# A change to a kernel

A Trainium2 kernel in Tile. Each change is traced through the code before it is run; then its result is given, and at the end why.

## The inputs

From the reference program:

~~~python
kernel_name = 'mk_gnn_preln_d1_gnn_r8_57709c'
_drawn_inputs = setup_inputs
def setup_inputs(seed: int=0):
    np.random.seed(seed)
    _w = jnp.asarray
    def _rec_inputs():
        import jax
        import jax.numpy as jnp
        _gk = jax.random.key(seed)
        x = -0.0003713 + 1 * jax.random.normal(jax.random.fold_in(_gk, 1), (12500, 128), jnp.float32)
        src = jax.random.randint(jax.random.fold_in(_gk, 2), (200000,), 0, 12500, jnp.int32)
        dst = jax.random.randint(jax.random.fold_in(_gk, 3), (200000,), 0, 12500, jnp.int32)
        _o = jnp.argsort(dst, stable=True)
        src = src[_o]
        dst = dst[_o]
        return (x, src, dst)
    x, src, dst = _rec_inputs()
    def _L0_gnn_setup():
        import jax, jax.numpy as jnp
        import numpy as np
        N, E, D, H = (12500, 75000, 128, 512)
        key = jax.random.key(seed)
        ks = jax.random.split(key, 9)
        s = 0.05
        return {'z': jax.random.normal(ks[0], (N, D), dtype=jnp.float32), 'edge_index': jax.random.randint(ks[1], (2, E), 0, N, dtype=jnp.int64), 'Wg': jax.random.normal(ks[2], (D, D), dtype=jnp.float32) * s, 'Ws': jax.random.normal(ks[3], (D, D), dtype=jnp.float32) * s, 'bg': jnp.zeros((D,), dtype=jnp.float32), 'W1': jax.random.normal(ks[4], (D, H), dtype=jnp.float32) * s, 'b1': jnp.zeros((H,), dtype=jnp.float32), 'W2': jax.random.normal(ks[5], (H, H), dtype=jnp.float32) * s, 'b2': jnp.zeros((H,), dtype=jnp.float32), 'W3': jax.random.normal(ks[6], (H, D), dtype=jnp.float32) * s, 'b3': jnp.zeros((D,), dtype=jnp.float32)}
    _L0_gnn_all = _L0_gnn_setup()
    _L0_gnn_in = {k: v for k, v in _L0_gnn_all.items() if k in ('Wg', 'Ws', 'bg', 'W1', 'b1', 'W2', 'b2', 'W3', 'b3')}
    del _L0_gnn_all
    return {'x': x, 'src': src, 'dst': dst, 'L0_gnn_Wg': _L0_gnn_in['Wg'], 'L0_gnn_Ws': _L0_gnn_in['Ws'], 'L0_gnn_bg': _L0_gnn_in['bg'], 'L0_gnn_W1': _L0_gnn_in['W1'], 'L0_gnn_b1': _L0_gnn_in['b1'], 'L0_gnn_W2': _L0_gnn_in['W2'], 'L0_gnn_b2': _L0_gnn_in['b2'], 'L0_gnn_W3': _L0_gnn_in['W3'], 'L0_gnn_b3': _L0_gnn_in['b3']}
def setup_inputs(seed=0):
    import zlib
    import numpy as np
    out = dict(_drawn_inputs(seed))
    spreads = {'L0_gnn_bg': (0.0, 0.1),
     'L0_gnn_b1': (0.0, 0.1),
     'L0_gnn_b2': (0.0, 0.1),
     'L0_gnn_b3': (0.0, 0.1)}
    factors = {}
    for name, (base, spread) in spreads.items():
        noise = np.random.default_rng([zlib.crc32(name.encode()), seed]).standard_normal(out[name].shape)
        drawn = base * np.exp(spread * noise) if base else spread * noise
        out[name] = jnp.asarray(drawn.astype(out[name].dtype))
    for name, factor in factors.items():
        out[name] = (out[name] * factor).astype(out[name].dtype)
    return out
~~~

## The kernel

This version passes the check below. Parts that the changes do not touch are left out, as marked.

~~~python
from contextlib import ExitStack
import concourse.bass as bass
import concourse.tile as tile
from concourse import mybir
from concourse._compat import with_exitstack
F32 = mybir.dt.float32
BF16 = mybir.dt.bfloat16
I32 = mybir.dt.int32
U8 = mybir.dt.uint8
AF = mybir.ActivationFunctionType
ALU = mybir.AluOpType
AX = mybir.AxisListType
PSUM = bass.MemoryType.PSUM
P = 128
# ... lines 15 to 32 stand in the diff
def windowed(ctx, tc, x, src, dst, Wg, Ws, bg, W1, b1, W2, b2, W3, b3, out, flag):
    nc = tc.nc
    N, D = x.shape
    (E,) = src.shape
    H = W1.shape[1]
    HM = H // P
    NT = -(-N // P)
    NP = NT * P
    ROW = CPR * P
    NROW = -(-E // ROW)
# ... lines 43 to 63 stand in the diff
        n += w
    blocks.append((n, N - n))
    assert 0 < N - n <= P
# ... lines 67 to 77 stand in the diff
    for t, a in ((rsrc, src), (rdst, dst)):
# ... lines 79 to 131 stand in the diff
            nc.vector.memset(r, pad)
            even = FULL // 16 * 16
            for s0, s1 in ((0, even), (even, FULL)):
                if s1 > s0:
                    nc.scalar.dma_start(r[s0:s1, :], a[s0 * ROW : s1 * ROW].rearrange("(p e) -> p e", e=ROW))
            nc.scalar.dma_start(r[FULL : FULL + 1, :REST], a[FULL * ROW : E].rearrange("(p e) -> p e", p=1))
            rf = sp.tile([NROW, ROW], F32, name="idx_f")
            nc.vector.tensor_copy(rf, r)
            for q0 in range(0, CPR, 4):
# ... lines 141 to 155 stand in the diff
            whole = min(N - t0 * P, k * P) // P
            rest = min(N - t0 * P, k * P) - whole * P
            if rest:
                nc.vector.memset(xt[:, whole, :], 0.0)
            nc.sync.dma_start(xt[:, :whole, :], x[t0 * P : (t0 + whole) * P, :].rearrange("(t p) d -> p t d", p=P))
# ... lines 161 to 189 stand in the diff
    nc.scalar.dma_start(ws, Ws)
    w1 = const.tile([P, H], F32, name="w1")
    nc.scalar.dma_start(w1, W1)
    w2 = const.tile([P, HM, H], F32, name="w2")
    nc.scalar.dma_start(w2, W2.rearrange("(k p) f -> p k f", p=P))
    w3 = const.tile([P, HM, D], F32, name="w3")
    nc.scalar.dma_start(w3, W3.rearrange("(k p) f -> p k f", p=P))
# ... lines 197 to 205 left out
    total = const.tile([1, len(blocks)], F32, name="total")
    ed = ctx.enter_context(tc.tile_pool(name="ed", bufs=3))
    ml = ctx.enter_context(tc.tile_pool(name="ml", bufs=2))
    rows_t, ohs, acc = {}, {}, {}
    class pe:
        def matmul(*a, **k):
            tc.keep_in_program_order(nc.tensor.matmul(*a, **k))
        def transpose(*a, **k):
            tc.keep_in_program_order(nc.tensor.transpose(*a, **k))
    def flat(t):
# ... lines 216 to 225 stand in the diff
    class act:
        def activation(*a, **k):
# ... lines 228 to 367 stand in the diff
        n = blocks[b][1]
        return n, 4 * (n / 2400 + 0.003), 0.5 + n / 1200
    def wide(b):
        return (P, 2) if blocks[b][1] <= P else (BLK, 1)
    def mean(b):
        n, mm, hop = costs(b)
        yield 0, 0
        mTs[b] = ml.tile([P, BLK], F32, name="mT")
        merged(b, mTs[b])
    def part0(b):
        n, mm, hop = costs(b)
        s, off = divmod(blocks[b][0], BLK)
        yield mm, 0
        p0 = flat(ps_m.tile([P, 4, P], F32, name="pm"))
# ... lines 382 to 388 stand in the diff
        size, bufs = wide(b)
        h0, h1s[b] = h0s.pop(b), ml.tile([P, HM, size], F32, name=f"h1_{size}", bufs=bufs)
        for m in range(HM):
            if spread and m > 1:
                yield 0, 0
            yield mm, hop if m == 0 else 0
            p1 = flat(ps_m.tile([P, 4, P], F32, name="pm"))
            pe.matmul(p1[:, :n], w1[:, m * P : (m + 1) * P], h0[:, :n], start=True, stop=True)
            act.activation(h1s[b][:, m, :n], p1[:, :n], AF.Tanh, bias=b1c[:, m : m + 1])
    def part2(b):
        n, mm, hop = costs(b)
        size, bufs = wide(b)
        if n == BLK:
            own_part(b)
        h1, h2s[b] = h1s.pop(b), ml.tile([P, HM, size], F32, name=f"h2_{size}", bufs=bufs)
        for m in range(HM):
            p2 = flat(ps_m.tile([P, 4, P], F32, name="pm"))
# ... lines 406 to 410 left out
            act.activation(h2s[b][:, m, :n], p2[:, :n], AF.Tanh, bias=b2c[:, m : m + 1])
    def part3(b):
        n, mm, hop = costs(b)
        h2 = h2s.pop(b)
        p3 = flat(ps_m.tile([P, 4, P], F32, name="pm"))
# ... lines 416 to 418 left out
        h3s[b] = ml.tile([P, BLK], F32, name="h3", bufs=1)
        act.activation(h3s[b][:, :n], p3[:, :n], AF.Identity, bias=b3c)
    def part4(b):
        n0, (n, mm, hop) = blocks[b][0], costs(b)
        k, whole = -(-n // P), n // P
        rest = n - whole * P
        xb, h3 = xss.pop(b), h3s.pop(b)
        yield k * 0.225, hop
        po = ps_t.tile([P, BLK // P, P], F32, name="pt")
        for t in range(k):
            r = min(P, n - t * P)
            pe.transpose(po[:r, t, :], h3[:, t * P : t * P + r], ident)
        o = ml.tile([P, BLK // P, D], F32, name="o")
        if whole:
            nc.vector.tensor_tensor(o[:, :whole], po[:, :whole], xb[:, :whole], op=ALU.add)
            stores.append((at, out[n0 : n0 + whole * P, :].rearrange("(t p) d -> p t d", p=P), o[:, :whole, :]))
        if rest:
            nc.vector.tensor_tensor(o[:rest, whole], po[:rest, whole], xb[:rest, whole], op=ALU.add)
            stores.append((at, out[n0 + whole * P : n0 + n, :], o[:rest, whole, :]))
# ... lines 438 to 447 stand in the diff
            )
        return one_by_one(
            *of(older, part3), *of(prev, part2), *of(older, part4), *of(prev, part3, part4),
            part(mean, b), part(part0, b), part(part1, b, False), *of(b, part2, part3, part4),
# ... lines 452 to 460 stand in the diff
    def soonest():
        two = work[: 2 if len(work) > 1 and work[1][3] < work[0][3] and work[0][4] else 1]
        return min(two, key=lambda w: max(w[2], now), default=None)
    def go_on(w):
        nonlocal now
        if w:
            now = max(now, w[2]) + w[1]
            w[1:4] = *next(w[0], (None, 0)), w[3] + 1
            w[2] += now
            if w[1] is None:
# ... lines 471 to 498 stand in the diff
        if c >= QUICK:
# ... lines 500 to 518 stand in the diff
        if c == QUICK:
            for b, (_, n) in enumerate(blocks):
                if n < BLK:
                    own_part(b)
    while soonest():
        go_on(soonest())
        store(NCH)
    seen = const.tile([1, 1], F32, name="seen")
    nc.vector.tensor_reduce(seen, total, AX.X, ALU.add)
    nc.vector.tensor_scalar(flag, seen, float(E), None, op0=ALU.not_equal)
def general(ctx, tc, x, src, dst, Wg, Ws, bg, W1, b1, W2, b2, W3, b3, out):
    nc = tc.nc
    N, D = x.shape
    (E,) = src.shape
    H = W1.shape[1]
    HM = H // P
    assert D == P and H % P == 0
    NT = -(-N // P)
    NP = NT * P
    TAIL = N - (NT - 1) * P
    NR = NP + P
    ROW = CPR * P
    NROW = -(-E // ROW)
    FULL = E // ROW
    REST = E - FULL * ROW
    NGROUP = -(-E // (NCOPY * P))
    assert NROW <= P and NT <= P and TAIL < P and REST
    dram = ctx.enter_context(tc.tile_pool(name="g_dram", bufs=1, space=bass.MemoryType.DRAM))
    const = ctx.enter_context(tc.tile_pool(name="g_const", bufs=1))
    keep = ctx.enter_context(tc.tile_pool(name="g_keep", bufs=1))
    htab = dram.tile([NP, D], F32, name="htab")
    agg = [dram.tile([NR, D], F32, name=f"agg{j}") for j in range(NCOPY)]
    jp = const.tile([P, P], I32, name="jp")
    nc.gpsimd.iota(jp, pattern=[[1, P]], base=0, channel_multiplier=-1)
    ident = const.tile([P, P], F32, name="ident")
    nc.vector.tensor_scalar(ident, jp, 0.0, None, op0=ALU.is_equal)
    before = const.tile([P, P], F32, name="before")
    nc.vector.tensor_scalar(before, jp, 0.0, None, op0=ALU.is_lt)
    lane_i = const.tile([P, P], I32, name="lane_i")
    nc.gpsimd.iota(lane_i, pattern=[[1, P]], base=0, channel_multiplier=0)
    lane = const.tile([P, P], BF16, name="lane")
    nc.vector.tensor_copy(lane, lane_i)
    spare_i = const.tile([P, 1], I32, name="spare_i")
    nc.gpsimd.iota(spare_i, pattern=[[1, 1]], base=NP, channel_multiplier=1)
    spare = const.tile([P, 1], F32, name="spare")
    nc.vector.tensor_copy(spare, spare_i)
    eps = const.tile([P, 1], F32, name="eps")
    nc.vector.memset(eps, EPS)
    pieces = [(t, min(GPIECE, NT - t)) for t in range(0, NT, GPIECE)]
    xs = []
    for i, (t0, nt) in enumerate(pieces):
        xt = keep.tile([P, nt, D], F32, name=f"x{i}")
        rows = min(N - t0 * P, nt * P)
        whole = rows // P
        if rows < nt * P:
            nc.vector.memset(xt[:, whole, :], 0.0)
        nc.sync.dma_start(xt[:, :whole, :], x[t0 * P : (t0 + whole) * P, :].rearrange("(t p) d -> p t d", p=P))
        if rows < nt * P:
            nc.sync.dma_start(xt[:TAIL, whole, :], x[(t0 + whole) * P : N, :])
        xs.append(xt)
    cols_pool = tc.tile_pool(name="g_cols", bufs=1)
    cols = cols_pool.__enter__()
    setup = tc.tile_pool(name="g_setup", bufs=1)
    sp = setup.__enter__()
    raw = {}
    for name, a, pad in (("src", src, 0), ("dst", dst, N)):
        r = sp.tile([NROW, ROW], I32, name=f"{name}_raw")
        nc.vector.memset(r, pad)
        even = FULL // 16 * 16
        for lo, hi in ((0, even), (even, FULL)):
            if hi > lo:
                nc.scalar.dma_start(r[lo:hi, :], a[lo * ROW : hi * ROW].rearrange("(p e) -> p e", e=ROW))
        nc.scalar.dma_start(r[FULL : FULL + 1, :REST], a[FULL * ROW : E].rearrange("(p e) -> p e", p=1))
        raw[name] = r
    wg = const.tile([P, D], F32, name="wg")
    nc.scalar.dma_start(wg, Wg)
    ws = const.tile([P, D], F32, name="ws")
    nc.scalar.dma_start(ws, Ws)
    w1 = const.tile([P, H], F32, name="w1")
    nc.scalar.dma_start(w1, W1)
    w2 = const.tile([P, HM, H], F32, name="w2")
    nc.scalar.dma_start(w2, W2.rearrange("(k p) f -> p k f", p=P))
    w3 = const.tile([P, HM, D], F32, name="w3")
# ... lines 602 to 609 left out
    b3r = const.tile([P, D], F32, name="b3r")
    nc.scalar.dma_start(b3r, bass.AP(tensor=b3.tensor, offset=b3.offset, ap=[[0, P], [1, D]]))
    ZC = NR * D // P // 9
    zero = sp.tile([P, ZC], F32, name="zero")
    nc.gpsimd.memset(zero, 0.0)
    for j in range(NCOPY):
        flat = agg[j].rearrange("(p r) d -> p (r d)", p=P)
        nc.sync.dma_start(
            flat.rearrange("p (i c) -> p i c", c=ZC), zero[:, None, :].to_broadcast([P, 9, ZC])
        )
    NCOL = NROW * CPR
    dcol = cols.tile([P, NROW, CPR], F32, name="dcol")
    scol = cols.tile([P, NROW, CPR], I32, name="scol")
    ps_tr = tc.tile_pool(name="g_ps_tr", bufs=2, space=PSUM)
    pst = ps_tr.__enter__()
    for name, col in (("src", scol), ("dst", dcol)):
        rf = sp.tile([NROW, ROW], F32, name=f"{name}_f", tag="rf")
        nc.vector.tensor_copy(rf, raw[name])
        for q0 in range(0, CPR, 4):
            p = pst.tile([P, 4, P], F32, name="tr")
            for q in range(4):
                nc.tensor.transpose(p[:, q, :NROW], rf[:, (q0 + q) * P : (q0 + q + 1) * P], ident[:NROW, :NROW])
            nc.vector.tensor_copy(col[:, :, q0 : q0 + 4], p[:, :, :NROW].rearrange("p q r -> p r q"))
    dcol = dcol.rearrange("p r q -> p (r q)")
    scol = scol.rearrange("p r q -> p (r q)")
# ... lines 635 to 646 left out
    hT = []
    with tc.tile_pool(name="g_ln", bufs=2) as ln:
        for i, (t0, nt) in enumerate(pieces):
            st = ln.tile([P, GPIECE, 6], F32, name="st")
            mv = ln.tile([P, GPIECE, 2], F32, name="mv")
# ... lines 652 to 654 left out
            rstd = ln.tile([P, GPIECE], F32, name="rstd")
            shift = ln.tile([P, GPIECE], F32, name="shift")
# ... lines 657 to 681 left out
    G = NCOPY
    with (
        tc.tile_pool(name="g_ed", bufs=2) as ed,
        tc.tile_pool(name="g_ed_in", bufs=GAHEAD + 1) as ed_in,
        tc.tile_pool(name="g_ps_b", bufs=2, space=PSUM) as ps_b,
        tc.tile_pool(name="g_ps_s", bufs=2, space=PSUM) as ps_s,
        tc.tile_pool(name="g_ps_d", bufs=1, space=PSUM) as ps_d,
    ):
        deg = ps_d.tile([P, NT], F32, name="deg")
        def gather(g):
            rows = ed_in.tile([P, G, D], F32, name="rows")
            for j in range(G):
                c = g * G + j
                nc.gpsimd.indirect_dma_start(
                    out=rows[:, j, :], out_offset=None, in_=htab,
                    in_offset=bass.IndirectOffsetOnAxis(ap=scol[:, c : c + 1], axis=0),
                )
            return rows
        def add(g, rows):
            cs = slice(g * G, (g + 1) * G)
            across = ps_b.tile([P, G, P], F32, name="across")
            for j in range(G):
                c = g * G + j
                nc.tensor.transpose(across[:, j, :], dcol[:, c : c + 1].to_broadcast([P, P]), ident)
            same = ed.tile([P, G, P], F32, name="same")
            nc.vector.tensor_tensor(
                same, across, dcol[:, cs][:, :, None].to_broadcast([P, G, P]), op=ALU.is_equal
            )
            dup = ed.tile([P, G, P], F32, name="dup")
            nc.vector.tensor_tensor(dup, same, before[:, None, :].to_broadcast([P, G, P]), op=ALU.mult)
            cnt = ed.tile([P, G], F32, name="cnt")
            nc.vector.tensor_reduce(cnt, dup, AX.X, ALU.add)
            off = ed.tile([P, G], F32, name="off")
            nc.vector.scalar_tensor_tensor(off, cnt, 0.0, to_spare[:, cs], op0=ALU.is_gt, op1=ALU.mult)
            idx = ed.tile([P, G], I32, name="idx", bufs=4)
            nc.vector.tensor_tensor(idx, off, dcol[:, cs], op=ALU.add)
            sums = ps_s.tile([P, G, D], F32, name="sums")
            for j in range(G):
                nc.tensor.matmul(sums[:, j, :], same[:, j, :], rows[:, j, :], start=True, stop=True)
            sums_sb = ed.tile([P, G, D], F32, name="sums_sb", bufs=4)
            nc.scalar.copy(sums_sb, sums)
            for j in range(G):
                nc.gpsimd.indirect_dma_start(
                    out=agg[j], out_offset=bass.IndirectOffsetOnAxis(ap=idx[:, j : j + 1], axis=0),
                    in_=sums_sb[:, j, :], in_offset=None, compute_op=ALU.add,
                )
            low = ed.tile([P, G, P], BF16, name="low")
            nc.vector.tensor_tensor(
                low, dlow[:, cs][:, :, None].to_broadcast([P, G, P]),
                lane[:, None, :].to_broadcast([P, G, P]), op=ALU.is_equal,
            )
            high = ed.tile([P, G, NT], BF16, name="high")
            nc.vector.tensor_tensor(
                high, dhigh[:, cs][:, :, None].to_broadcast([P, G, NT]),
                lane[:, None, :NT].to_broadcast([P, G, NT]), op=ALU.is_equal,
            )
            for j in range(G):
                nc.tensor.matmul(
                    deg, low[:, j, :], high[:, j, :],
                    start=(g == 0 and j == 0), stop=(g == NGROUP - 1 and j == G - 1),
                )
# ... lines 743 to 747 left out
        nc.vector.tensor_scalar(rdeg, deg, 1.0, None, op0=ALU.max)
        nc.vector.reciprocal(rdeg, rdeg)
    cols_pool.__exit__(None, None, None)
    with (
        tc.tile_pool(name="g_ml_in", bufs=3) as ml_in,
        tc.tile_pool(name="g_ml", bufs=2) as ml,
        tc.tile_pool(name="g_ps_t", bufs=2, space=PSUM) as ps_t,
        tc.tile_pool(name="g_ps_m", bufs=4, space=PSUM) as ps_m,
        tc.tile_pool(name="g_ps_o", bufs=2, space=PSUM) as ps_o,
    ):
        for t0 in range(0, NT, 4):
# ... lines 759 to 761 left out
            parts = ml_in.tile([P, NCOPY, 4, D], F32, name="parts")
# ... lines 763 to 775 left out
            pt = ps_t.tile([P, 4, P], F32, name="pt")
            for t in range(k):
                nc.tensor.transpose(pt[:, t, :], mean[:, t, :], ident)
            mT = ml.tile([P, 4 * P], F32, name="mT")
            nc.vector.tensor_copy(mT[:, :n], pt[:, :k, :].rearrange("p t n -> p (t n)"))
            p0 = ps_m.tile([P, 4 * P], F32, name="pm")
            nc.tensor.matmul(p0[:, :n], ws, hT[i][:, a * P : a * P + n], start=True, stop=False)
            nc.tensor.matmul(p0[:, :n], wg, mT[:, :n], start=False, stop=True)
            h0 = ml.tile([P, 4 * P], F32, name="h0")
            nc.scalar.activation(h0[:, :n], p0[:, :n], AF.Relu, bias=bgc)
            h1 = ml.tile([P, HM, 4 * P], F32, name="h1")
            for m in range(HM):
                p1 = ps_m.tile([P, 4 * P], F32, name="pm")
# ... lines 789 to 792 left out
                p2 = ps_m.tile([P, 4 * P], F32, name="pm")
# ... lines 794 to 817 left out
    keep = ctx.enter_context(tc.tile_pool(name="flags", bufs=1))
# ... lines 819 to 830 left out
def kernel(**inputs):
# ... lines 832 to 838 left out
    for name in _INS:
        a = _np.ascontiguousarray(inputs[name])
        arrays[f"in_{name}_dram"] = a
        args.append(nc.dram_tensor(f"in_{name}_dram", a.shape, _mybir.dt.from_np(a.dtype), kind="ExternalInput").ap())
    for i, (shape, dtype) in enumerate(_OUTS):
        dt = _mybir.dt.from_np(_np.dtype(dtype))
        args.append(nc.dram_tensor(f"out_{i}_dram", shape, dt, kind="ExternalOutput").ap())
# ... lines 846 to 850 left out
~~~

## The check

Each version is built for the chip and then run in the instruction-level simulator with its race detector on. The run must end, and the outputs must be finite and agree with the reference within bounds. A version can fail by a data race, a semaphore race, a deadlock, NaN or inf, wrong values, a read of memory that it has not written, or a refusal by the build. The simulator fills memory that was never written with NaN and refuses most reads of bytes that still belong to an earlier tile. Tile gives a tile its slot at its first write; tiles of one tag take their slots in the order in which the code first writes them, while other ready work may be reordered; a deadlock over slots is found when the kernel is built.

## Change 1, to the kernel above

~~~diff
--- before.py
+++ after.py
@@ -15,18 +15,19 @@
 EPS = 1e-5
 CPR = 16
 BLK = 512
-PIECE = 14
+PIECE = 16
+QUAD = 4
 GRP = 8
-NRAW = 10
+KMAX = 13
+NRAW = 11
 RAW0 = 256
 STEP = 40
 AHEAD = 40
 LATE = 12
-LEAD = 16
+LEAD = 6
 QUICK = 1312
-WINDOWS = ((0, 144), (1496, 88), (1536, 56), (1552, 40))
-W_RAW = 160
-W_MAX = max(W_RAW, *(w for _, w in WINDOWS))
+MARGINS = ((0, 68), (1496, 40), (1536, 24), (1552, 16))
+LAST = (6, 4, 3)
 NCOPY = 4
 GPIECE = 16
 GAHEAD = 3
@@ -43,21 +44,37 @@
     FULL = E // ROW
     REST = E - FULL * ROW
     NCH = -(-E // P)
-    LAST = E - (NCH - 1) * P
     NCOL = NROW * CPR
     RAW1 = RAW0 + NRAW * STEP
+    SPLIT = 3 * D
     per = N * P // E
-    assert D == P and H % P == 0 and per * E == N * P and RAW0 % GRP == STEP % GRP == 0
-    assert all(c % GRP == 0 for c, _ in WINDOWS) and RAW1 <= WINDOWS[1][0]
+    assert D == P and H % P == 0 and per * E == N * P
+    def reach_of(k):
+        return per * k + 2 * per
+    W_MAX = reach_of(KMAX)
+    PLACE = W_MAX + 2 * MARGINS[0][1]
+    assert W_MAX <= P and 2 * PLACE <= BLK
+    groups = []
+    def cut(c0, c1):
+        groups.extend((c, min(KMAX, c1 - c), None) for c in range(c0, c1, KMAX))
+    cut(0, RAW0)
+    for u in range(NRAW):
+        groups.append((RAW0 + u * STEP, GRP, u))
+        if u < NRAW - 1:
+            cut(RAW0 + u * STEP + GRP, RAW0 + (u + 1) * STEP)
+    cut(RAW0 + (NRAW - 1) * STEP + GRP, NCH - sum(LAST))
+    for k in LAST:
+        groups.append((groups[-1][0] + groups[-1][1], k, None))
+    assert groups[-1][0] + groups[-1][1] == NCH
+    group_of = {c: g for g, (c0, k, _) in enumerate(groups) for c in range(c0, c0 + k)}
+    ends = {c0 + k - 1: g for g, (c0, k, _) in enumerate(groups)}
     def raw(c):
-        return RAW0 <= c < RAW1 and (c - RAW0) % STEP < GRP
-    def first(w, span=per):
-        return (span - w) // 2
-    def window(c):
-        if raw(c):
-            return per * (c - c % GRP) + first(W_RAW, per * GRP), W_RAW
-        w = [w for c0, w in WINDOWS if c0 <= c][-1]
-        return per * c + first(w), w
+        return groups[group_of[c]][2] is not None
+    def span(g):
+        c0, k, _ = groups[g]
+        m = [m for c, m in MARGINS if c <= c0][-1]
+        lo = max(per * c0 - m, 0)
+        return lo, min(per * c0 + m + reach_of(k), N)
     blocks, n = [], 0
     for w in [BLK] * (N // BLK - 1) + [BLK // 2] + [P] * 2 + [P - 16]:
         blocks.append((n, w))
@@ -67,11 +84,10 @@
     dram = ctx.enter_context(tc.tile_pool(name="dram", bufs=1, space=bass.MemoryType.DRAM))
     const = ctx.enter_context(tc.tile_pool(name="const", bufs=1))
     raws = ctx.enter_context(tc.tile_pool(name="raws", bufs=1))
-    rows_in = ctx.enter_context(tc.tile_pool(name="rows_in", bufs=AHEAD))
     ps_c = ctx.enter_context(tc.tile_pool(name="ps_c", bufs=1, space=PSUM))
-    ps_a = ctx.enter_context(tc.tile_pool(name="ps_a", bufs=2, space=PSUM))
+    ps_g = ctx.enter_context(tc.tile_pool(name="ps_g", bufs=2, space=PSUM))
+    ps_p = ctx.enter_context(tc.tile_pool(name="ps_p", bufs=1, space=PSUM))
     ps_m = ctx.enter_context(tc.tile_pool(name="ps_m", bufs=3, space=PSUM))
-    ps_b = ctx.enter_context(tc.tile_pool(name="ps_b", bufs=1, space=PSUM))
     ps_t = ctx.enter_context(tc.tile_pool(name="ps_t", bufs=1, space=PSUM))
     rsrc = const.tile([P, NRAW, GRP], I32, name="rsrc")
     rdst = const.tile([P, NRAW, GRP], I32, name="rdst")
@@ -79,53 +95,54 @@
         a = a[RAW0 * P : RAW1 * P].rearrange("(u e) -> u e", u=NRAW)[:, : GRP * P]
         for u0, u1 in ((0, 1), (1, NRAW)):
             nc.sync.dma_start(t[:, u0:u1], a[u0:u1].rearrange("u (p k) -> p u k", p=P))
-    jp = const.tile([P, P], I32, name="jp")
-    nc.gpsimd.iota(jp, pattern=[[1, P]], base=0, channel_multiplier=-1)
+    jp = const.tile([P, PLACE], I32, name="jp")
+    nc.gpsimd.iota(jp, pattern=[[1, PLACE]], base=0, channel_multiplier=-1)
     lane_i = const.tile([P, W_MAX], I32, name="lane_i")
     nc.gpsimd.iota(lane_i, pattern=[[1, W_MAX]], base=0, channel_multiplier=0)
-    row_i = const.tile([P, NROW], I32, name="row_i")
-    nc.gpsimd.iota(row_i, pattern=[[per * CPR, NROW]], base=0, channel_multiplier=0)
-    q_i = const.tile([P, CPR], I32, name="q_i")
-    nc.gpsimd.iota(q_i, pattern=[[per, CPR]], base=first(WINDOWS[0][1]), channel_multiplier=0)
     raw_rows = []
     for g in range(NRAW):
-        t = raws.tile([P, GRP, D], F32, name=f"raw{g}")
+        t = raws.tile([P, GRP, D + 2], F32, name=f"raw{g}")
         for j in range(GRP):
             nc.gpsimd.indirect_dma_start(
-                out=t[:, j, :], out_offset=None, in_=x,
+                out=t[:, j, :D], out_offset=None, in_=x,
                 in_offset=bass.IndirectOffsetOnAxis(ap=rsrc[:, g, j : j + 1], axis=0),
             )
         raw_rows.append(t)
     ident = const.tile([P, P], F32, name="ident")
-    nc.vector.tensor_scalar(ident, jp, 0.0, None, op0=ALU.is_equal)
-    ones = const.tile([P, P], BF16, name="ones")
-    nc.vector.memset(ones, 1.0)
+    nc.vector.tensor_scalar(ident, jp[:, :P], 0.0, None, op0=ALU.is_equal)
     eps = const.tile([P, 1], F32, name="eps")
     nc.vector.memset(eps, EPS)
+    top = const.tile([P, P], F32, name="top")
+    nc.vector.memset(top, 0.0)
+    nc.vector.memset(top[:1, :], 1.0)
     shared = ps_c.tile([P, BLK], F32, name="shared")
-    lane, row_f = shared[:, :W_MAX], shared[:, W_MAX : W_MAX + NROW]
-    stats_raw = shared[:, BLK - 2 * NRAW * GRP :].rearrange("p (s c) -> p s c", s=2)
-    assert W_MAX + NROW + 2 * NRAW * GRP <= BLK
+    lane, shift_lane = shared[:, :W_MAX], shared[:, W_MAX : W_MAX + PLACE]
     nc.vector.tensor_copy(lane, lane_i)
-    htab = dram.tile([NP, D], F32, name="htab")
+    nc.vector.tensor_copy(shift_lane, jp)
+    NROWS = AHEAD // GRP + 1
+    rows_bufs = [const.tile([P, GRP, SPLIT + 2], BF16, name=f"rows{i}") for i in range(NROWS)]
+    for t in rows_bufs:
+        nc.vector.memset(t[:, :, SPLIT:], 1.0)
+    for t in raw_rows:
+        nc.vector.memset(t[:, :, D:], 1.0)
+    htab = dram.tile([NP, SPLIT], BF16, name="htab")
     scol = const.tile([P, NCOL], I32, name="scol")
-    dloc = const.tile([P, NCOL], F32, name="dloc")
-    def spread(f, k):
-        return f[:, :, None].to_broadcast([P, k, D])
-    def centre(pool, xt, k, stats, bufs=2):
-        nc.vector.tensor_reduce(stats[:, 0], xt, AX.X, ALU.add)
-        nc.vector.scalar_tensor_tensor(xt, spread(stats[:, 0], k), -1.0 / D, xt, op0=ALU.mult, op1=ALU.add)
-        sq = pool.tile([P, k, D], F32, name=f"sq{k}", bufs=bufs)
-        if bufs > 1:
-            nc.scalar.activation(sq, xt, AF.Square)
-        else:
-            nc.vector.tensor_tensor(sq, xt, xt, op=ALU.mult)
-        nc.vector.tensor_reduce(stats[:, 1], sq, AX.X, ALU.add)
-    def factors(stats):
-        nc.scalar.activation(stats[:, 1], stats[:, 1], AF.Sqrt, bias=eps, scale=1.0 / D)
-        nc.vector.reciprocal(stats[:, 1], stats[:, 1])
-    def scale(h, xt, k, stats):
-        nc.vector.scalar_tensor_tensor(h, xt, 0.0, spread(stats[:, 1], k), op0=ALU.max, op1=ALU.mult)
+    dcol = const.tile([P, NCOL], F32, name="dcol")
+    firsts = const.tile([P, len(groups)], F32, name="firsts")
+    rstd = const.tile([P, NT], F32, name="rstd")
+    shift = const.tile([P, NT], F32, name="shift")
+    rstd_r = const.tile([P, NRAW * GRP], F32, name="rstd_r")
+    shift_r = const.tile([P, NRAW * GRP], F32, name="shift_r")
+    mv_r = const.tile([P, NRAW * GRP, 2], F32, name="mv_r")
+    def moments(pool, xt, k, mv):
+        st = pool.tile([P, PIECE, 6], F32, name="st")
+        for t in range(k):
+            nc.vector.bn_stats(st[:, t, :], xt[:, t, :D])
+            nc.vector.bn_aggr(mv[:, t, :], st[:, t, :])
+    def factors(mv, scale, off):
+        nc.scalar.activation(scale, mv[:, :, 1], AF.Sqrt, bias=eps)
+        nc.vector.reciprocal(scale, scale)
+        nc.vector.scalar_tensor_tensor(off, mv[:, :, 0], -1.0, scale, op0=ALU.mult, op1=ALU.mult)
     with tc.tile_pool(name="setup", bufs=1) as sp, tc.tile_pool(name="ln", bufs=2) as ln:
         def indices(name, a, pad, keep):
             r = sp.tile([NROW, ROW], I32, name="idx_raw")
@@ -141,15 +158,14 @@
                 p = ps_m.tile([P, 4, P], F32, name="pm")
                 for q in range(4):
                     nc.tensor.transpose(p[:, q, :NROW], rf[:, (q0 + q) * P : (q0 + q + 1) * P], ident[:NROW, :NROW])
-                keep(q0, p[:, :, :NROW].rearrange("p q r -> p r q"))
-        def by_row(t):
-            return t.rearrange("p (r q) -> p r q", q=CPR)
-        def keep_src(q0, p):
-            nc.vector.tensor_copy(by_row(scol)[:, :, q0 : q0 + 4], p)
-        def keep_dst(q0, p):
-            nc.vector.tensor_tensor(
-                by_row(dloc)[:, :, q0 : q0 + 4], p, by_row(low)[:, :, q0 : q0 + 4], op=ALU.subtract
-            )
+                to = keep.rearrange("p (r q) -> p r q", q=CPR)[:, :, q0 : q0 + 4]
+                nc.vector.tensor_copy(to, p[:, :, :NROW].rearrange("p q r -> p r q"))
+        banks = 0
+        def bank():
+            nonlocal banks
+            pool, name = ((ps_g, "grp"), (ps_p, "scr"), (ps_g, "grp"), (ps_t, "pt"))[banks % 4]
+            banks += 1
+            return pool.tile([P, QUAD, P], F32, name=name)
         pieces = [(0, 4), (4, PIECE - 4)] + [(t, min(PIECE, NT - t)) for t in range(PIECE, NT, PIECE)]
         for i, (t0, k) in enumerate(pieces):
             xt = ln.tile([P, PIECE, D], F32, name="xt", bufs=3)
@@ -161,29 +177,48 @@
             if rest:
                 nc.sync.dma_start(xt[:rest, whole, :], x[(t0 + whole) * P : N, :])
             if i == 1:
-                indices("src", src, 0, keep_src)
-            stats = ps_a.tile([P, BLK], F32, name="agg")[:, : 2 * k].rearrange("p (s t) -> p s t", s=2)
-            xt = xt[:, :k]
-            centre(ln, xt, k, stats)
-            factors(stats)
-            h = ln.tile([P, PIECE, D], F32, name="h")
-            scale(h[:, :k], xt, k, stats)
-            nc.sync.dma_start(htab[t0 * P : (t0 + k) * P, :].rearrange("(t p) d -> p t d", p=P), h[:, :k])
-        low = sp.tile([P, NCOL], F32, name="low")
-        nc.vector.tensor_copy(row_f, row_i)
-        nc.vector.tensor_tensor(
-            by_row(low), row_f[:, :, None].to_broadcast([P, NROW, CPR]), q_i[:, None, :].to_broadcast([P, NROW, CPR]),
-            op=ALU.add,
-        )
-        for c0, w in WINDOWS[1:]:
-            v = low[:, c0:]
-            nc.vector.tensor_scalar(v, v, float(first(w) - window(c0 - 1)[0] + per * (c0 - 1)), None, op0=ALU.add)
-        indices("dst", dst, 2 * N, keep_dst)
-        steps, at = (t[:, RAW0:RAW1].rearrange("p (u k) -> p u k", k=STEP) for t in (dloc, low))
-        nc.vector.scalar_tensor_tensor(
-            steps[:, :, :GRP], rdst, float(first(WINDOWS[0][1]) - first(W_RAW, per * GRP)),
-            at[:, :, :1].to_broadcast([P, NRAW, GRP]), op0=ALU.add, op1=ALU.subtract,
-        )
+                indices("src", src, 0, scol)
+            mv = ln.tile([P, PIECE, 2], F32, name="mv")
+            moments(ln, xt, k, mv)
+            factors(mv[:, :k], rstd[:, t0 : t0 + k], shift[:, t0 : t0 + k])
+            h3 = ln.tile([P, PIECE, 3, D], BF16, name="h3")
+            for a in range(0, k, QUAD):
+                n = min(QUAD, k - a)
+                h = bank()
+                for t in range(n):
+                    at = t0 + a + t
+                    nc.scalar.activation(
+                        h[:, t, :], xt[:, a + t, :], AF.Relu, bias=shift[:, at : at + 1], scale=rstd[:, at : at + 1]
+                    )
+                for j in range(2):
+                    nc.scalar.copy(h3[:, a : a + n, j, :], h[:, :n, :])
+                    left = h3[:, a : a + n, 2, :] if j else h[:, :n, :]
+                    nc.vector.tensor_tensor(left, h[:, :n, :], h3[:, a : a + n, j, :], op=ALU.subtract)
+            nc.sync.dma_start(
+                htab[t0 * P : (t0 + k) * P, :].rearrange("(t p) d -> p t d", p=P),
+                h3[:, :k].rearrange("p t s d -> p t (s d)"),
+            )
+        indices("dst", dst, 2 * N, dcol)
+        base, kept = {}, 0
+        starts = [c0 for c0, _, _ in groups]
+        steps = [c for c in starts if RAW0 <= c < RAW1 - STEP]
+        late = [c for c in starts if c >= RAW1 - STEP + GRP]
+        runs = [[c for c in starts if c < RAW0], *([c for c in steps if c % STEP == j] for j in sorted({c % STEP for c in steps}))]
+        runs += [[RAW1 - STEP], late[: 1 - len(LAST)], *([c] for c in late[1 - len(LAST) :])]
+        for c0 in range(0, NCOL, BLK):
+            c1 = min(NCOL, c0 + BLK)
+            p = ps_m.tile([P, 4, P], F32, name="pm").rearrange("p a b -> p (a b)")
+            nc.tensor.matmul(p[:, : c1 - c0], top, dcol[:, c0:c1], start=True, stop=True)
+            for run in runs:
+                run = [c for c in run if c0 <= c < c1]
+                if run:
+                    step = run[1] - run[0] if len(run) > 1 else 1
+                    assert run == list(range(run[0], run[-1] + 1, step))
+                    nc.vector.tensor_copy(
+                        firsts[:, kept : kept + len(run)], p[:, run[0] - c0 : run[-1] - c0 + 1 : step]
+                    )
+                    base.update((c, firsts[:, kept + i : kept + i + 1]) for i, c in enumerate(run))
+                    kept += len(run)
     wg = const.tile([P, D], F32, name="wg")
     nc.scalar.dma_start(wg, Wg)
     ws = const.tile([P, D], F32, name="ws")
@@ -216,10 +251,10 @@
         return t.rearrange("p a b -> p (a b)")
     def sp_dma(*a):
         tc.keep_in_program_order(nc.sync.dma_start(*a))
-    def gather(c):
-        r = rows_in.tile([P, D], F32, name="rows")
+    def gather(i, c):
+        r = rows_bufs[i // GRP % NROWS][:, i % GRP]
         nc.gpsimd.indirect_dma_start(
-            out=r, out_offset=None, in_=htab,
+            out=r[:, :SPLIT], out_offset=None, in_=htab,
             in_offset=bass.IndirectOffsetOnAxis(ap=scol[:, c : c + 1], axis=0),
         )
         rows_t[c] = r
@@ -228,140 +263,124 @@
             tc.keep_in_program_order(nc.scalar.activation(*a, **k))
         def copy(*a):
             tc.keep_in_program_order(nc.scalar.copy(*a))
-    def raw_stats(i):
-        return stats_raw[:, :, i * GRP : (i + 1) * GRP]
+    def raw_moments(i):
+        moments(ed, raw_rows[i], GRP, mv_r[:, i * GRP : (i + 1) * GRP])
     def raw_scaled(i):
         h = raw_rows[i]
-        scale(h, h, GRP, raw_stats(i))
         for j in range(GRP):
+            at = i * GRP + j
+            act.activation(h[:, j, :D], h[:, j, :D], AF.Relu, bias=shift_r[:, at : at + 1], scale=rstd_r[:, at : at + 1])
             rows_t[RAW0 + i * STEP + j] = h[:, j]
-    OHS = 4
-    oh_bufs = [const.tile([P, GRP, WINDOWS[0][1]], F32, name=f"oh{i}") for i in range(OHS)]
-    counts = {}
+    places = {}
     def onehot(g):
-        k = min(GRP, NCH - g * GRP)
-        lo, w = window(g * GRP)
-        is_raw = raw(g * GRP)
-        oh = ed.tile([P, GRP, W_RAW], F32, name="ohr", bufs=2) if is_raw else oh_bufs[g % OHS]
+        c0, k, u = groups[g]
+        w = reach_of(k)
+        first = base[c0]
+        near = ed.tile([P, KMAX], F32, name="near", bufs=4)
+        dsts = dcol[:, c0 : c0 + k] if u is None else rdst[:, u, :]
+        nc.vector.tensor_scalar(near[:, :k], dsts, first, None, op0=ALU.subtract)
+        if u is None:
+            oh = ed.tile([P, KMAX, W_MAX], BF16, name="oh", bufs=3)
+        else:
+            oh = ed.tile([P, GRP, reach_of(GRP)], F32, name="ohr", bufs=2)
         nc.vector.tensor_tensor(
             oh[:, :k, :w], lane[:, None, :w].to_broadcast([P, k, w]),
-            dloc[:, g * GRP : g * GRP + k][:, :, None].to_broadcast([P, k, w]), op=ALU.is_equal,
+            near[:, :k][:, :, None].to_broadcast([P, k, w]), op=ALU.is_equal,
         )
         ohs[g] = oh
-        for c in range(g * GRP, g * GRP + k):
-            lo, w = window(c)
-            for b, (n0, m) in enumerate(blocks):
-                a0, a1 = max(lo, n0), min(lo + w, n0 + m)
-                if a0 < a1:
-                    if b not in counts:
-                        counts[b] = ed.tile([P, BLK], BF16, name="deg", bufs=3) if m > P else ed.tile(
-                            [P, P], BF16, name="deg_s", bufs=4
-                        )
-                        nc.vector.memset(counts[b][:, :m], 0.0)
-                    d = counts[b][:, a0 - n0 : a1 - n0]
-                    nc.vector.scalar_tensor_tensor(
-                        d, lane[:, a0 - lo : a1 - lo], dloc[:, c : c + 1], d, op0=ALU.is_equal, op1=ALU.add
+        lo, hi = span(g)
+        place = ed.tile([P, PLACE], F32, name="place", bufs=3)
+        nc.vector.tensor_scalar(
+            place[:w, : hi - lo], shift_lane[:w, : hi - lo], float(lo), first[:w], op0=ALU.add, op1=ALU.is_equal
+        )
+        place_b = ed.tile([P, PLACE], BF16, name="place_b", bufs=3)
+        act.copy(place_b[:w, : hi - lo], place[:w, : hi - lo])
+        places[g] = place, place_b
+    reach = [[g for g in range(len(groups)) if span(g)[0] < n + m and span(g)[1] > n] for n, m in blocks]
+    placed = {}
+    def add(c):
+        g = group_of[c]
+        c0, k, u = groups[g]
+        w = reach_of(k)
+        if c == c0:
+            acc[g] = ps_g.tile([P, QUAD, P], F32, name="grp").rearrange("p a b -> p (a b)")
+        rows = rows_t.pop(c)
+        n = rows.shape[-1]
+        pe.matmul(acc[g][:w, :n], ohs[g][:, c - c0, :w], rows, start=(c == c0), stop=(c == c0 + k - 1))
+        if c < c0 + k - 1:
+            return
+        del ohs[g]
+        sums = acc.pop(g)
+        total_of = ed.tile([P, D], F32, name="sums", bufs=2)
+        in_deg = ed.tile([P, 1], BF16, name="in_deg", bufs=2)
+        nc.vector.tensor_scalar(in_deg[:w], sums[:w, n - 1 : n], 256.0, None, op0=ALU.min)
+        if u is None:
+            nc.vector.tensor_reduce(
+                total_of[:w], sums[:w, :SPLIT].rearrange("p (s d) -> p d s", s=3), AX.X, ALU.add
+            )
+        else:
+            nc.vector.tensor_copy(total_of[:w], sums[:w, :D])
+        edges[g] = total_of, in_deg
+    edges = {}
+    def put(g):
+        c0, k, _ = groups[g]
+        w = reach_of(k)
+        lo, hi = span(g)
+        (total_of, in_deg), (place, place_b) = edges.pop(g), places.pop(g)
+        scr = ps_p.tile([P, QUAD, P], F32, name="scr").rearrange("p a b -> p (a b)").rearrange("p (s n) -> p s n", s=2)
+        pe.matmul(scr[:, 1, : hi - lo], in_deg[:w].to_broadcast([w, P]), place_b[:w, : hi - lo], start=True, stop=True)
+        pe.matmul(scr[:, 0, : hi - lo], total_of[:w], place[:w, : hi - lo], start=True, stop=True)
+        for b, (n0, m) in enumerate(blocks):
+            a0, a1 = max(lo, n0), min(hi, n0 + m)
+            if a0 < a1:
+                if b not in placed:
+                    placed[b] = ml.tile([P, 2, BLK], F32, name="placed", bufs=3) if m > P else ml.tile(
+                        [P, 2, P], F32, name="placed_s", bufs=4
                     )
-    reach = [[] for _ in blocks]
-    for c in range(NCH):
-        lo, w = window(c)
-        for b, (n, m) in enumerate(blocks):
-            if lo < n + m and lo + w > n:
-                reach[b].append(c)
-    rds = {}
-    def count(b):
-        n, m = blocks[b]
-        dg = flat(ps_m.tile([P, 4, P], F32, name="pm"))
-        pe.matmul(dg[:, :m], ones, counts.pop(b)[:, :m], start=True, stop=True)
-        rd = ml.tile([P, BLK], F32, name="rd", bufs=3)
-        nc.vector.tensor_scalar(rd[:, :m], dg[:, :m], 1.0, None, op0=ALU.max)
-        nc.vector.tensor_reduce(total[:, b : b + 1], dg[:1, :m], AX.X, ALU.add)
-        nc.vector.reciprocal(rd[:, :m], rd[:, :m])
-        rds[b] = rd
-    across = [[c for c in reach[b] if c in reach[b + 1]] for b in range(len(blocks) - 1)] + [[]]
-    inside = [[c for c in cs if c not in across[b] and (b == 0 or c not in across[b - 1])] for b, cs in enumerate(reach)]
-    assert all(sum(c in cs for cs in across + inside) == 1 for c in range(NCH))
-    edge = {}
-    def edge_span(b):
-        spans = [window(c) for c in across[b]]
-        return min(lo for lo, _ in spans), max(lo + w for lo, w in spans)
-    def add(c):
-        rows, oh = rows_t.pop(c), ohs[c // GRP][:, c % GRP]
-        lo, w = window(c)
-        b = min(b for b, cs in enumerate(reach) if c in cs)
-        n, m = blocks[b]
-        if c in across[b]:
-            e0, e1 = edge_span(b)
-            if c == across[b][0]:
-                edge[b] = ps_b.tile([P, BLK], F32, name="edge")
-            pe.matmul(
-                edge[b][:, lo - e0 : lo - e0 + w], rows, oh[:, :w], start=(c == across[b][0]),
-                stop=(c == across[b][-1]), skip_group_check=True,
-            )
-            if c == across[b][-1]:
-                sums = ed.tile([P, 288], F32, name="sums", bufs=4)
-                act.copy(sums[:, : e1 - e0], edge.pop(b)[:, : e1 - e0])
-                edges[b] = sums
-            return
-        a0, a1 = max(lo, n), min(lo + w, n + m)
-        if b not in acc:
-            acc[b] = ps_a.tile([P, BLK], F32, name="agg")
-            start = True
-        else:
-            start = False
-        pe.matmul(
-            acc[b][:, a0 - n : a1 - n], rows, oh[:, a0 - lo : a1 - lo], start=start,
-            stop=(c == inside[b][-1]), skip_group_check=True,
-        )
-    edges = {}
+                    nc.vector.memset(placed[b][:, :, :m], 0.0)
+                to = placed[b][:, :, a0 - n0 : a1 - n0]
+                nc.vector.tensor_tensor(to, scr[:, :, a0 - lo : a1 - lo], to, op=ALU.add)
     def merged(b, mT):
         n, m = blocks[b]
-        rd = rds.pop(b)
-        parts = []
-        if inside[b]:
-            spans = [window(c) for c in inside[b]]
-            parts.append((max(min(lo for lo, _ in spans), n), min(max(lo + w for lo, w in spans), n + m), acc[b], n))
-        for e in (b - 1, b):
-            if e >= 0 and across[e]:
-                e0, e1 = edge_span(e)
-                parts.append((max(e0, n), min(e1, n + m), edges[e], e0))
-        cuts = sorted({a for a0, a1, _, _ in parts for a in (a0, a1)})
-        for a0, a1 in zip(cuts, cuts[1:]):
-            over = [t[:, a0 - o : a1 - o] for p0, p1, t, o in parts if p0 <= a0 and a1 <= p1]
-            out = mT[:, a0 - n : a1 - n]
-            s = over[0]
-            for t in over[1:]:
-                nc.vector.tensor_tensor(out, s, t, op=ALU.add)
-                s = out
-            nc.vector.tensor_tensor(out, s, rd[:, a0 - n : a1 - n], op=ALU.mult)
+        both = placed.pop(b)
+        rd = flat(ps_m.tile([P, 4, P], F32, name="pm"))
+        nc.vector.tensor_reduce(total[:, b : b + 1], both[:1, 1, :m], AX.X, ALU.add)
+        nc.vector.tensor_scalar(both[:, 1, :m], both[:, 1, :m], 1.0, None, op0=ALU.max)
+        nc.vector.reciprocal(rd[:, :m], both[:, 1, :m])
+        nc.vector.tensor_tensor(mT[:, :m], both[:, 0, :m], rd[:, :m], op=ALU.mult)
     owns, hTs, xss, stores = {}, {}, {}, []
-    def own(s):
-        n0 = s * BLK
-        n = min(BLK, N - n0)
-        k = -(-n // P)
-        hb = ml.tile([P, BLK // P, D], F32, name="hb", bufs=3)
-        sp_dma(hb[:, :k], htab[n0 : n0 + k * P, :].rearrange("(t p) d -> p t d", p=P))
-        owns[s] = hb
-    def own_turned(s):
-        k = -(-min(BLK, N - s * BLK) // P)
-        hb = owns.pop(s)
-        pt = ps_t.tile([P, BLK // P, P], F32, name="pt")
-        for t in range(k):
-            pe.transpose(pt[:, t, :], hb[:, t, :], ident)
-        hT = ml.tile([P, BLK], F32, name="hT", bufs=3)
-        act.copy(hT[:, : k * P], pt[:, :k, :].rearrange("p t n -> p (t n)"))
-        hTs[s] = hT
-    def own_part(b):
-        n0, n = blocks[b]
+    def rows_of(s, n0, n, xb):
         whole = n // P
-        if n == BLK:
-            xb = ml.tile([P, BLK // P, D], F32, name="xb")
-        else:
-            xb = ml.tile([P, -(-n // P), D], F32, name=f"xs{b}", bufs=1)
         if whole:
             sp_dma(xb[:, :whole, :], x[n0 : n0 + whole * P, :].rearrange("(t p) d -> p t d", p=P))
         if n > whole * P:
             sp_dma(xb[: n - whole * P, whole, :], x[n0 + whole * P : n0 + n, :])
+        s[n0] = xb
+    def own(s):
+        n0 = s * BLK
+        rows_of(owns, n0, min(BLK, N - n0), ml.tile([P, BLK // P, D], F32, name="xb", bufs=5))
+    def own_turned(s):
+        n0 = s * BLK
+        n = min(BLK, N - n0)
+        xb = owns[n0]
+        hb = ml.tile([P, BLK // P, D], F32, name="hb", bufs=1)
+        pt = ps_t.tile([P, BLK // P, P], F32, name="pt")
+        for t in range(-(-n // P)):
+            r, at = min(P, n - t * P), n0 // P + t
+            act.activation(hb[:r, t, :], xb[:r, t, :], AF.Relu, bias=shift[:r, at : at + 1], scale=rstd[:r, at : at + 1])
+        for t in range(-(-n // P)):
+            r = min(P, n - t * P)
+            pe.transpose(pt[:, t, :r], hb[:r, t, :], ident[:r, :r])
+        hT = ml.tile([P, BLK], F32, name="hT", bufs=3)
+        act.copy(hT[:, :n], flat(pt)[:, :n])
+        hTs[s] = hT
+    def own_part(b):
+        n0, n = blocks[b]
+        if n == BLK:
+            xss[b] = owns.pop(n0)
+            return
+        xb = ml.tile([P, -(-n // P), D], F32, name=f"xs{b}", bufs=1)
+        rows_of(owns, n0, n, xb)
         xss[b] = xb
     mTs, h0s, h1s, h2s, h3s = {}, {}, {}, {}, {}
     def costs(b):
@@ -382,7 +401,7 @@
         pe.matmul(p0[:, :n], ws, hTs[s][:, off : off + n], start=True, stop=False)
         yield mm, n / 90
         pe.matmul(p0[:, :n], wg, mTs.pop(b)[:, :n], start=False, stop=True)
-        h0s[b] = ml.tile([P, BLK], F32, name="h0")
+        h0s[b] = ml.tile([P, BLK], F32, name="h0", bufs=1)
         act.activation(h0s[b][:, :n], p0[:, :n], AF.Relu, bias=bgc)
     def part1(b, spread):
         n, mm, hop = costs(b)
@@ -438,10 +457,10 @@
     def one_by_one(*parts):
         for part in parts:
             yield from part()
-    def layers(b, prev, older):
+    def layers(b, prev, older, quick):
         part = lambda f, *a: lambda: f(*a)
         of = lambda block, *parts: [] if block is None else [part(f, block) for f in parts]
-        if reach[b][-1] + LEAD < QUICK:
+        if not quick:
             return one_by_one(
                 part(mean, b), *of(older, part3), part(part0, b), *of(prev, part2), *of(older, part4),
                 part(part1, b, True),
@@ -452,9 +471,10 @@
         )
     order = [c for c in range(NCH) if not raw(c)]
     work, done, nxt, behind = [], 0, 0, 0
-    ngrp = -(-NCH // GRP)
-    span = BLK // per
+    ngrp = len(groups)
+    span_c = BLK // per
     now = at = 0
+    waiting, put_at, slow = [], {}, set()
     def store(upto):
         while stores and stores[0][0] <= upto:
             sp_dma(*stores.pop(0)[1:])
@@ -471,28 +491,24 @@
                 work.remove(w)
     own(0)
     own(1)
-    own(2)
     own_turned(0)
     onehot(0)
     onehot(1)
-    counted = 0
+    raw_at = {c0: u for c0, _, u in groups if u is not None}
     for c in range(NCH):
-        g = c // GRP
+        g = group_of[c]
         at = c
         store(c if c >= QUICK else c - LATE)
-        if c % GRP == 0 and g + 2 < ngrp:
+        if c == groups[g][0] and g + 2 < ngrp:
+            if groups[g + 2][2] is not None:
+                raw_scaled(groups[g + 2][2])
             onehot(g + 2)
-            if raw((g + 2) * GRP):
-                raw_scaled(((g + 2) * GRP - RAW0) // STEP)
             if 2 <= g < 2 + NRAW:
-                centre(ed, raw_rows[g - 2], GRP, raw_stats(g - 2), bufs=1)
+                raw_moments(g - 2)
             if g == 2 + NRAW:
-                factors(stats_raw)
-        while c % GRP == GRP // 2 and counted < len(blocks) and reach[counted][-1] // GRP <= g + (c >= QUICK):
-            count(counted)
-            counted += 1
+                factors(mv_r, rstd_r, shift_r)
         while nxt < len(order) and nxt < behind + AHEAD:
-            gather(order[nxt])
+            gather(nxt, order[nxt])
             nxt += 1
         if not raw(c):
             behind += 1
@@ -500,19 +516,30 @@
             there = 7.5 + 1.251 * (NRAW * GRP + order.index(c))
             while soonest() and max(now, soonest()[2]) < there:
                 go_on(soonest())
-            now = max(now, there) + 0.27
+            now = max(now, there) + 0.3
+        while waiting and waiting[0][0] <= c:
+            put_at[waiting[0][1]] = c
+            put(waiting.pop(0)[1])
+            now += 0.8
         add(c)
-        lead = LEAD if c < QUICK else 2
-        if done < len(blocks) and (c - lead if across[done] else c) >= reach[done][-1]:
-            quick = reach[done][-1] + LEAD >= QUICK
-            prev, older = (i if i >= 0 and reach[i][-1] + LEAD < QUICK else None for i in (done - 1, done - 2))
+        if c in ends:
+            waiting.append((c + (3 if c < NCH - 16 else 1), ends[c]))
+        if c == NCH - 1:
+            while waiting:
+                put(waiting.pop(0)[1])
+        lead = LEAD if c < QUICK else 0
+        while done < len(blocks) and (c == NCH - 1 or all(g in put_at and put_at[g] + lead <= c for g in reach[done])):
+            quick = c >= QUICK
+            prev, older = (i if i >= 0 and i in slow else None for i in (done - 1, done - 2))
             older = None if quick and prev is None else older
-            work.append([layers(done, prev, older), 0, 0, 0, quick and blocks[done][1] <= P])
+            if not quick:
+                slow.add(done)
+            work.append([layers(done, prev, older, quick), 0, 0, 0, quick and blocks[done][1] <= P])
             done += 1
-        if c % span == span // 2 and (c // span + 1) * BLK < N:
-            own_turned(c // span + 1)
-            if (c // span + 3) * BLK < N:
-                own(c // span + 3)
+        if c % span_c == span_c // 2 and (c // span_c + 1) * BLK < N:
+            own_turned(c // span_c + 1)
+            if (c // span_c + 2) * BLK < N:
+                own(c // span_c + 2)
         if c < QUICK:
             if c % 2 == 0:
                 go_on(work[0] if work else None)
~~~

### Trace

1. The diff, hunk by hunk.
   - Constants: PIECE 16, QUAD 4, KMAX 13, NRAW 11, LEAD 6, MARGINS, LAST.
   - Groups and `span(g)` replace the fixed windows.
   - Pools: `rows_in`, `ps_a` and `ps_b` go; `ps_g` (2) and `ps_p` (1) arrive.
   - Setup: `jp` widens to PLACE, raw tiles to D+2, six `rows{i}` bf16 tiles appear, `htab` becomes bf16 [NP, 384], and `top` and `firsts` are new.
   - Layer norm moves to `bn_stats`, with a three-way bf16 split.
   - Group bases come through a matmul with `top`.
   - Edges: `near`, `oh`, `ohr`, `place`, `place_b`, `sums`, `in_deg`, `scr` and `placed`. `own` now reads x, and `own_turned` recomputes h.
   - The main loop gains `waiting`, `put_at` and `put`.

2. Shapes. per = 8, NCH = 1563, NCOL = 1568, W_MAX = 8*13+16 = 120, PLACE = 120+136 = 256. `2 * PLACE <= BLK` holds at 512. `lane` and `shift_lane` take 376 of 512 floats. PSUM banks are 1+2+1+3+1 = 8, which fits exactly. Accumulator rows are 386 floats, within one bank.

3. Do the groups satisfy the asserts? `cut(0,256)` starts at 0, 13, ..., 247: 20 groups. Each of ten steps gives 256+40u, then 264, 277 and 290 +40u: 40 groups. Then 656. `cut(664,1550)` gives 664, ..., 1535, 1548: 69 groups. LAST adds 1550, 1556 and 1560. `late[: 1 - len(LAST)]` keeps 1550, which breaks the step of 13. In the block from 1536, however, the run is [1548, 1550], step 2, and `list(range(1548, 1551, 2))` equals it. Across 512 and 1024 the pieces stay arithmetic. Columns kept: 20+40+1+72 = 133, which is `len(groups)`.

4. Is the base right? `top` has ones in row 0, so the matmul returns `dcol[0, c]` on every partition. That edge is also the first edge of a raw group in the `(p k)` layout. `place` tests j - p + lo == first, so column j is node first + p. The map is right. A dst outside the margins would lower `total`, and `flag` would be set.

5. The split: bf16(h), the residue back into PSUM as fp32, bf16 of it, then the last residue into slot 2. Each `tensor_tensor` has one PSUM input. `in_deg` is an integer capped at 256, exact in bf16. In `scr`, the second matmul's start clears only bits of the bank, not data (the Trainium skill's PSUM page), and the first half was already complete, so its counts survive.

6. `rows_bufs`: 48 places, and gather i is written only when i < behind + 40. The reader of i-48 is already in the code, so the order is settled by tracked dependencies. The ones in `t[:, :, SPLIT:]` are never overwritten, since the gather writes `r[:, :SPLIT]`.

7. Raw groups: `raw_moments(g - 2)` runs for g = 2..12, giving 0..10. `factors` runs at g = 13, and the first `raw_scaled` at g = 18. Writers precede readers.

8. Slots of `oh`: at the start of g, groups g, g+1 and g+2 are live and g-1 has had its last `add` traced. Three slots suffice.

9. Slots of `place` and `place_b`, three each. Do they suffice? A place lives until `put(g)`. `waiting.append((c + (3 if c < NCH - 16 else 1), ends[c]))` defers `put(g-1)` to start(g)+2. At start(g), `onehot(g + 2)` writes the fourth live place, while g-1, g and g+1 hold the three slots. So `place(g+2)` must wait for `put(g-1)`, which stands later in the code. First case: c = 13 writes place(3), and `put(0)` comes at c = 15. A wait on later code is harmless only if nothing ordered closes a loop.

10. What is ordered? `act.copy(place_b[:w, : hi - lo], place[:w, : hi - lo])` goes through `keep_in_program_order` on ScalarE, so every later `act` call stands behind it, as long as the ScalarE calls between are kept too. All `pe` calls are likewise ordered, and `put(g-1)` stands behind every `pe` call traced at start(g) and start(g)+1. The question: in those two chunks, does any `pe` call need an `act` call written after the onehot?

11. `own_turned` does. It issues `act.activation(hb[:r, t, :], ...)` and then `pe.transpose(pt[:, t, :r], hb[:r, t, :], ...)`. It runs where `c % span_c == span_c // 2`, so c = 32 mod 64: 32, 96, 160, 224, 288, 352, 416 and so on. Starts below 256 near these are 26, 39, 91, 104, 156, 169, 221 and 234; none equals the trigger or one less. For 288 the starts are 277 and 290; for 352 they are 344 and 357. For 416 the start is 256 + 4*40 = 416 exactly: a hit.

12. By hand at c = 416. Groups are 410 (k = 6, ends 415), 416 (raw), 424 and 437. Group 397 ended at 409 and was put at 412. Group 410 was queued at 415 for 418. At 416 `onehot` of group 437 is traced: places of 410, 416 and 424 fill the three slots, so 437 waits for `put(410)`. Then `act.copy` of its `place_b` is traced, then `add(416)`, then at the loop's end `own_turned(7)`, since 7*512 < 12500. Nothing puts 410 at 416 or 417.

13. The cycle: `place` of 437 waits for the slot released after `pe.matmul(... place[...])` of `put(410)`. That matmul is behind the transposes of `own_turned(7)` in kept PE order. Those need `hb`, written by `act.activation`. That activation is behind `act.copy` of `place_b(437)` in kept ScalarE order. That copy needs `place(437)`. Vector work may be reordered freely, but no edge of the loop depends on VectorE's order.

14. Is an edge escapable? The loop's `hb` is this call's own tile, so an earlier one cannot serve. `place_b(437)` has the same three-slot limit and independently waits on `put(410)`. No branch skips `place` for raw groups. The loop stands.

15. Elsewhere: `own` holds xb for s, s+1 and later in five slots until `own_part` and `part4`. Some MLP lines are left out, so no further claim is made. `hb` rows beyond the tail are sliced by `r`, and only `hT[:, :n]` is read, so no unwritten read shows there.

16. Weighing: arithmetic, bases and operand rules close. The slot loop at chunk 416 is certain on every schedule and is met while the kernel is built, before any value exists. The forecast is a deadlock over the slots of `place`.

Verdict before the run: it deadlocks (chance of passing: 7 in 100).

### Result

The version deadlocked.

~~~text
DeadlockException: Deadlock detected!
Tile xb_3993 (needed by I-3994, InstDMACopy from kernel.py::253) is waiting for a slot of tag 'xb' (without tag= or offset=, a tile's tag is its name) of pool 'ml' (bufs=5); all of that tag's slots are held by xb_1840, xb_2306, xb_2714, xb_3122, xb_3546.
Tile place_3972 (needed by I-3973, InstTensorScalarPtr from kernel.py::293) is waiting for a slot of tag 'place' (without tag= or offset=, a tile's tag is its name) of pool 'ed' (bufs=3); all of that tag's slots are held by place_3748, place_3840, place_3923.
Tile near_4275 (needed by I-4276, InstTensorScalarPtr from kernel.py::281) is waiting for a slot of tag 'near' (without tag= or offset=, a tile's tag is its name) of pool 'ed' (bufs=4); all of that tag's slots are held by near_4017, near_4104, near_4183, near_4230.
Tile placed_5004 (needed by I-5005, InstMemset from kernel.py::340) is waiting for a slot of tag 'placed' (without tag= or offset=, a tile's tag is its name) of pool 'ml' (bufs=3); all of that tag's slots are held by placed_3726, placed_4208, placed_4563.
If the tiles on a line above must be live at the same time, raise bufs= for their tag or give some of them another tag.
  line 873, in kernel: with _tile.TileContext(nc) as tc:
~~~

## Trying a fix

Step 13 found it. `place_3972` is group 437's tile; `place_3748`, `place_3840` and `place_3923` belong to groups 410, 416 and 424. `xb_3993` is `own(8)` in that same chunk, 416. The `near` and `placed` lines are later waits behind it. No place is needed before its own group starts.

~~~diff
--- before.py
+++ after.py
@@ -289,4 +289,8 @@
         )
         ohs[g] = oh
+    def placing(g):
+        c0, k, _ = groups[g]
+        w = reach_of(k)
+        first = base[c0]
         lo, hi = span(g)
         place = ed.tile([P, PLACE], F32, name="place", bufs=3)
@@ -500,4 +504,6 @@
         at = c
         store(c if c >= QUICK else c - LATE)
+        if c == groups[g][0]:
+            placing(g)
         if c == groups[g][0] and g + 2 < ngrp:
             if groups[g + 2][2] is not None:
~~~

At the start of group g only the place of g-1 still awaits its `put`, so the new one is the second of three and every slot wait points to earlier code. The same holds for `place_b`, and SBUF use does not grow. Every group is placed, the last two included. Left risks: `h0` with one slot when two small blocks interleave after QUICK, the five `xb` slots, left-out MLP lines, and values never yet run. They weigh moderately. Chance of passing: 76 in 100.

The patched version passed the check.

The pass confirms the cause and cures the fault for the check: five `xb` slots, three `place` slots and one `h0` slot suffice; the patched version was not run on a chip. It gives up having `place` and `place_b` built two groups ahead; VectorE may still reorder the `place` write, while the ScalarE copy keeps its new position. Four slots on both tags would be another place to mend, if room for them is freed in SBUF.

## Why change 1 failed

A slot wait may point to later code only if the access that frees the slot does not itself depend on the waiting write, through any chain of data dependencies, kept orders and other slot waits. Here the kept orders come from `tc.keep_in_program_order` in `act` and `pe`, and the missing slot from `bufs=3`. Before the change no `place` tile existed: one-hots met the gathered rows directly, and no reader was deferred by `waiting`. The `xb` line was a wait behind the loop.

On a chip. The build stops while the instructions are being ordered, so no program exists and nothing reaches a chip.

The trace in hindsight. Steps 9 to 13 decided it: three slots, four live places, and the hit at chunk 416. They hold when recounted. Step 15 left `xb` open, resting on left-out MLP lines; the pass with five slots shows that its wait closed no second loop. Step 8's three `oh` slots are borne out, since the patched version keeps them.

To carry over. When a change delays the last reader of a tile past the start of the next group, count live tiles at the moment the look-ahead writes its next one. If they exceed `bufs`, look for any chain of data dependencies, kept orders and other slot waits that makes the delayed reader depend on the waiting write. Here the work in the delay window that tied the kept ScalarE order to the kept PE order closed it, where the two periods coincided. Then ask whether the tile has to be written that early at all.
